# A change to a kernel

A Trainium2 kernel in raw Bass. Each change is traced through the code before it is run; then its result is given, and at the end why.

## The inputs

From the reference program:

~~~python
kernel_name = 'mk_perceiver_d2_seqx_r2_6d8007'
~~~

The reference program's inputs, by name, type and shape:

~~~text
x: float32 [32, 32, 512]
ctx_1024: float32 [32, 257, 512]
L0_xattn_Wq: float32 [512, 512]
L0_xattn_bq: float32 [512]
L0_xattn_Wk: float32 [512, 512]
L0_xattn_bk: float32 [512]
L0_xattn_Wv: float32 [512, 512]
L0_xattn_bv: float32 [512]
L0_attn_ln_gamma: float32 [512]
L0_attn_ln_beta: float32 [512]
L0_attn_w_qkv: float32 [3072, 512]
L0_attn_w_out: float32 [512, 1024]
L0_attn_b_out: float32 [512]
L0_ffn_gate_w: float32 [16, 512]
L0_ffn_gate_bias: float32 [16]
L0_ffn_w1: float32 [16, 256, 512]
L0_ffn_w2: float32 [16, 512, 256]
L0_ffn_w3: float32 [16, 256, 512]
L0_ffn_ws1: float32 [256, 512]
L0_ffn_ws2: float32 [512, 256]
L0_ffn_ws3: float32 [256, 512]
L1_xattn_W_Q: float32 [512, 512]
L1_xattn_b_Q: float32 [512]
L1_xattn_W_K: float32 [512, 512]
L1_xattn_b_K: float32 [512]
L1_xattn_W_V: float32 [512, 512]
L1_xattn_b_V: float32 [512]
L1_xattn_W_O: float32 [512, 512]
L1_xattn_b_O: float32 [512]
L1_attn_wq: float32 [512, 64]
L1_attn_wk: float32 [512, 64]
L1_attn_wv: float32 [512, 64]
L1_attn_fcq_w: float32 [64, 1024]
L1_attn_fcq_b: float32 [1024]
L1_attn_fck_w: float32 [64, 1024]
L1_attn_fck_b: float32 [1024]
L1_attn_fcv_w: float32 [64, 1024]
L1_attn_fcv_b: float32 [1024]
L1_attn_fco_w: float32 [1024, 512]
L1_attn_fco_b: float32 [512]
L1_ffn_w12: float32 [8, 2048, 512]
L1_ffn_w3: float32 [8, 512, 1024]
L1_ffn_gate_w: float32 [8, 512]
~~~

## The kernel

This version passes the check below. Parts that the changes do not touch are left out, as marked.

~~~python
from contextlib import ExitStack
import numpy as np
import concourse.bass as bass
from concourse import mybir
F32 = mybir.dt.float32
F32R = mybir.dt.float32r
U32 = mybir.dt.uint32
ALU = mybir.AluOpType
ACT = mybir.ActivationFunctionType
AX_X = mybir.AxisListType.X
P = 128
B, NQ, D = 32, 32, 512
# ... lines 13 to 15 left out
NT = T // P
SEQ = P // NQ
DC = D // P
HALF = 512
# ... lines 20 to 26 left out
UNIT = 6 * D
# ... lines 28 to 32 left out
F_SIZE, R_SIZE = 74 * 256, 69 * 256
# ... lines 34 to 37 left out
        self.engine, self.sem, self.done, self.turn, self.k, self.per = engine, sem, 0, 0, 0, 0
# ... lines 39 to 49 left out
class Area:
    def __init__(self, tensor, size, at=0):
        self.tensor, self.size, self.at = tensor, size, at
    def take(self, *shape):
        n = int(np.prod(shape))
        at, self.at = self.at, self.at + n + n % 2
        assert self.at <= self.size, ("arena", self.at, self.size)
        ap = self.tensor[:, at:at + n]
        if len(shape) > 1:
            names = "abcd"[:len(shape)]
            ap = ap.rearrange(f"p ({' '.join(names)}) -> p {' '.join(names)}", **dict(zip(names, shape)))
        return ap
def build(nc, d, out):
    with ExitStack() as ctx:
# ... lines 64 to 66 left out
        def sem(name):
            layer_sems.append(nc.alloc_semaphore(name=name))
            return layer_sems[-1]
        def gather_sem(name):
            return nc.alloc_semaphore(name=name)
# ... lines 72 to 89 left out
        def mm3(psum, lh, ll, rh, rl, first=True, last=True):
# ... lines 91 to 100 left out
        def layer_norm(tag, affine=None, ahead=None, keep=None):
# ... lines 102 to 106 left out
            root, var2, rstd2, offset, table = (f.take(NT) for _ in range(5))
            s_stats, s_mom, s_root, s_off = (sem(f"{tag}_{n}") for n in ("statistics", "moments", "root", "offsets"))
            s_xn, s_xa, s_turned, s_hi, s_lo, s_links = (
# ... lines 110 to 208 left out
        def split_programs(tag, weights, staging):
            s_ld = [sem(f"{tag}_weight{k}") for k in range(len(weights))]
            s_hi = [sem(f"{tag}_high{k}") for k in range(len(weights))]
            s_w = [sem(f"{tag}_split{k}") for k in range(len(weights))]
            slots = len(staging)
            def load(eng, which=range(len(weights))):
                for k in which:
                    if k >= slots:
                        eng.wait_ge(s_w[k - slots], 1)
                    eng.dma_start(staging[k % slots], weights[k][2]).then_inc(s_ld[k], 16)
# ... lines 219 to 222 left out
            def low(eng, which=range(len(weights))):
                for k in which:
                    hi, lo, _ = weights[k]
# ... lines 226 to 231 left out
        def gain_loads(eng=None):
# ... lines 233 to 238 left out
        def cross_one_head():
# ... lines 240 to 244 left out
            staging = [f.take(DC, D) for _ in range(3)]
# ... lines 246 to 265 left out
            s_mom, s_root, s_xn, s_turned, s_hi, s_lo, s_mm, s_out = (
# ... lines 267 to 270 left out
            def load_rows(eng, n, u):
                eng.dma_start(cl[u][0:SEQ, :], d["ctxLast"][bass.ds(SEQ * n, SEQ), :]).then_inc(s_cl[u], 16)
                for j in range(SEQ):
                    eng.dma_start(cn[u][j], d["ctx"][SEQ * n + j, 0:2 * P, :]
                                  .rearrange("(k p) e -> p k e", p=P)).then_inc(s_ctx[u][j], 16)
# ... lines 276 to 280 left out
            with nc.sbuf_tensor("ra_fold", [P, R_FOLD], F32R) as ra2:
# ... lines 282 to 284 left out
                with nc.Block() as block:
# ... lines 286 to 333 left out
                    def _(eng):
# ... lines 335 to 367 left out
                        for c in range(DC):
                            eng.wait_ge(s_mh, c + 1)
                            dve.tensor_tensor(m[1][:, c, :], banks[:, MB + c, :], m[0][:, c, :].bitcast(F32),
                                              ALU.subtract).then_inc(s_ml, 1)
                        for n in range(NT):
                            eng.wait_ge(s_hi, n + 1)
                            own = slice(n * P, (n + 1) * P)
                            dve.tensor_tensor(xl[:, :, own], chunks(banks[:, n % L, :]), xh[:, :, own].bitcast(F32),
                                              ALU.subtract).then_inc(s_lo, 1)
# ... lines 377 to 417 left out
            with nc.sbuf_tensor("fa_cross", [P, F_CROSS], F32) as fa2:
# ... lines 419 to 456 left out
                at = [(r.take(DC, P), r.take(DC, P)) for _ in range(2)]
# ... lines 458 to 468 left out
                with nc.Block() as block:
# ... lines 470 to 489 left out
                    def _(eng):
                        def q_tile(n, u):
                            eng.wait_ge(s_sc, SEQ * n + SEQ)
                            act.activation(qg[u], qp[:, :, bass.ts(n, P)], ACT.Copy).then_inc(s_qg, 1)
# ... lines 494 to 497 left out
                        def a_high(n, u):
                            eng.wait_ge(s_at, n + 1)
                            act.activation(at[u][0], chunks(banks[:, 6, :]), ACT.Copy).then_inc(s_ah, 1)
                        eng.sem_inc(s_exp, LEAD)
# ... lines 502 to 513 left out
                    def _(eng):
                        links = Links(eng, s_links)
                        eng.sem_inc(s_pt, LEAD)
                        eng.sem_inc(s_a, LEAD)
                        eng.sem_inc(s_al, 1)
                        eng.sem_inc(s_xa, 1)
# ... lines 520 to 534 left out
                        def a_low(n, u):
                            eng.wait_ge(s_ah, n + 1)
                            dve.tensor_tensor(at[u][1], chunks(banks[:, 6, :]), at[u][0].bitcast(F32),
                                              ALU.subtract).then_inc(s_al, 1)
# ... lines 539 to 573 left out
                    def _(eng):
                        eng.sem_inc(s_sc, 2 * SEQ)
                        eng.sem_inc(s_pv, SEQ)
# ... lines 577 to 638 left out
        def self_attention(tag, low_rank):
            scale = float(DH) ** -0.5
            HD = HH * DH
# ... lines 642 to 656 left out
            if low_rank:
                fw, rw = Area(fa, F_SIZE, f1), Area(ra, R_SIZE, R_SIZE - 4 * DC * P)
                staging = [fw.take(DC, 2 * P)]
                w64 = rw.take(DC, 2 * P), rw.take(DC, 2 * P)
                load, high, low, s_w = split_programs(f"{tag}0", [(*w64, columns(d["L1_attn_w64"]))], staging)
                layer_norm("ne", ahead=((load, high, low), (0,), (0,)))
                s_mm, s_hi, s_lo = sem(f"{tag}0_product"), sem(f"{tag}0_high"), sem(f"{tag}0_low")
# ... lines 664 to 666 left out
            def constant_loads(eng):
# ... lines 668 to 671 left out
                for dst, src in loads:
                    eng.dma_start(dst, src).then_inc(s_cl, 16)
# ... lines 674 to 687 left out
            if low_rank:
              with nc.Block() as block:
# ... lines 690 to 698 left out
                def _(eng):
                    for j, (h, k) in enumerate(jobs):
                        eng.wait_ge(s_mm, j + 1)
                        own = slice(0, DH if k else P)
                        act.activation((rqk, rv)[k][0][own, h * HALF:(h + 1) * HALF], banks[own, j, :],
                                       ACT.Copy).then_inc(s_hi, 1)
# ... lines 705 to 707 left out
                def _(eng):
                    for j, (h, k) in enumerate(jobs):
                        eng.wait_ge(s_hi, j + 1)
# ... lines 711 to 729 left out
        def half_weights(tag, low_rank, hh, HD, EC, f1, r1, rqk, rv):
# ... lines 731 to 736 left out
            tail = Area(fa, F_SIZE, F_SIZE - 4 * HD).take(4, HD)
            staging = [tail, f.take(4, HD), f.take(4, HD)]
            if low_rank:
# ... lines 740 to 742 left out
                weights = [(*wqk, d["L1_attn_fcqk"][:, heads]), (*wv, d["L1_attn_fcv"][:, heads]),
                           (*wo, d["L1_attn_fco_w"][heads, :].rearrange("(c p) n -> p c n", p=P))]
                staging = [tail[:, 0, :], tail[:, 1, :], staging[1]]
                w = (wqk, wqk, wv, wo)
            else:
# ... lines 748 to 752 left out
                weights = [(*wq, part(0)), (*wk, part(1)), (*wv, part(2)),
# ... lines 754 to 761 left out
        def half_of_heads(tag, low_rank, hh, scale, HD, EC, bo, pb, mask, ss, bqc, bkc, rqk, rv, buffers, programs,
# ... lines 763 to 771 left out
            with nc.Block() as block:
# ... lines 773 to 795 left out
                def _(eng):
                    for j, (k, e, h) in enumerate(jobs):
                        eng.wait_ge(s_mm, j + 1)
                        dst = (qt, kt)[k][:, e, h * HALF:(h + 1) * HALF]
# ... lines 800 to 831 left out
            s_passed, s_qk, s_xb, s_began, s_tr = (
# ... lines 833 to 842 left out
            def there(n):
                return not isinstance(n, int) or n < NT
            with nc.Block() as block:
# ... lines 846 to 870 left out
                def _(eng):
                    def qk_tile(n, u):
                        eng.wait_ge(s_s, n + 1)
                        act.activation(qg[u], qt[:, :, bass.ts(n, P)], ACT.Copy)
                        act.activation(kg[u], kt[:, :, bass.ts(n, P)], ACT.Copy).then_inc(s_qk, 1)
# ... lines 876 to 878 left out
                    def keep_v(n, u):
                        eng.wait_ge(s_v, n + 1 + LEAD)
                        eng.wait_ge(s_o, n + 1)
                        act.activation(vg[u], chunks(banks[:, 4 * u, :]), ACT.Copy).then_inc(s_vg, 1)
                    def o_high(n, u):
                        eng.wait_ge(s_o, n + 1 + LEAD)
                        act.activation(ot[u][0], chunks(banks[:, 4 * u + 3, :]), ACT.Copy).then_inc(s_oh, 1)
# ... lines 886 to 913 left out
                def _(eng):
                    links = Links(eng, s_links)
                    eng.sem_inc(s_xa, LEAD)
                    def shifted(n, u):
# ... lines 918 to 921 left out
                        eng.sem_inc(s_passed, 1)
# ... lines 923 to 929 left out
                        dve.tensor_tensor(by_bank(sh[u]), source, tops.unsqueeze(3).to_broadcast([P, 2, EC, NQ]),
                                          ALU.subtract).then_inc(s_sh, 1)
                    def o_low(n, u):
                        eng.wait_ge(s_oh, n + 1)
                        dve.tensor_tensor(ot[u][1], chunks(banks[:, 4 * u + 3, :]), ot[u][0].bitcast(F32),
                                          ALU.subtract).then_inc(s_ol, 1)
# ... lines 936 to 963 left out
                def _(eng):
                    eng.sem_inc(s_s, LEAD)
                    eng.sem_inc(s_v, LEAD)
                    eng.sem_inc(s_o, LEAD)
                    def scores(n, u):
                        eng.wait_ge(s_qk, n + 1)
                        eng.sem_inc(s_began, 1)
# ... lines 971 to 1015 left out
        class Plan:
            def __init__(self, layer):
# ... lines 1018 to 1024 left out
                self.first = 1 if self.shared else 0
                self.ranks = self.experts + 2 * self.first
                self.offsets = U // self.group
                self.staged = S_ = (3, 2)[layer]
                f = self.area = Area(rest, REST)
                self.xn = [f.take(D) for _ in range(NT)]
                self.staging = [f.take(3 * D) for _ in range(S_)]
                self.slot = f.take(self.choices, NT)
                self.weight = f.take(self.choices, NT)
                self.count = f.take(self.routed)
                self.offset = f.take(self.offsets, self.routed)
                E = self.experts
                self.end, self.expert = f.take(E), f.take(E)
# ... lines 1038 to 1049 stand in the diff
            gate_high, gate_low, kept = r.take(DC, P), r.take(DC, P), r.take(NT, E)
            zeros = f.take(D)
            gate, gbias = f.take(DC, P), f.take(E)
# ... lines 1053 to 1055 left out
            tri, tiles, before = plan.tri, plan.tiles, plan.before
# ... lines 1057 to 1060 left out
            choice_slot, choice_weight = f.take(K, NT, E), f.take(K, NT, E)
            slot = f.take(K, NT)
            s_ld, s_tri, s_clear, s_gate, s_mm, s_act, s_in, s_kept, s_links = (
# ... lines 1064 to 1078 left out
            def load_gate(eng, _):
                if layer == 0:
                    eng.dma_start(gbias, d["L0_ffn_gate_bias"].partition_broadcast(P)).then_inc(s_ld, 16)
                eng.wait_ge(s_clear, 1)
                eng.dma_start(gate[:, :, 0:E], d["L0_ffn_gateT" if layer == 0 else "L1_ffn_gateT"]
                              .rearrange("(c p) e -> p c e", p=P)).then_inc(s_ld, 16)
# ... lines 1085 to 1089 left out
            def gate_highs(eng, which):
                if which:
                    eng.wait_ge(s_ld, 32 if layer == 0 else 16)
                    act.activation(gate_high, gate, ACT.Copy).then_inc(s_gate, 1)
            def gate_lows(eng, _):
# ... lines 1095 to 1109 left out
                pool.tensor_tensor(gate_low, gate, gate_high.bitcast(F32), ALU.subtract).then_inc(s_gate, 1)
            layer_norm(norm, ahead=((load_gate, gate_highs, gate_lows), (0,), (0,)), keep=plan.xn)
            with nc.Block() as block:
# ... lines 1113 to 1116 left out
                def _(eng):
                    eng.wait_ge(s_mm, 1)
                    act.activation(logits[0:E].rearrange("e (h t) -> e h t", h=NHALF), banks[0:E, 4:4 + NHALF, :],
                                   ACT.Copy).then_inc(s_act, 1)
# ... lines 1121 to 1128 left out
                def _(eng):
# ... lines 1130 to 1142 left out
                    else:
# ... lines 1144 to 1146 left out
                        dve.tensor_tensor(t1, sel, mx.unsqueeze(2).to_broadcast([P, NT, E]),
                                          ALU.subtract).then_inc(s_in, 1)
                    compare(links, sel, E, rank)
                    dve.tensor_scalar(kept, rank, float(K), None, ALU.is_lt).then_inc(s_kept, 1)
# ... lines 1151 to 1202 left out
        def experts(tag, plan, w, to=None):
            STAGED = plan.staged
            U, R, K, FIRST_TILES = plan.units, plan.slots, plan.choices, plan.shared // 2
            E, J = plan.experts, plan.routed
            units = U * plan.ranks
            y_dram = nc.dram_tensor(f"{tag}_y_scratch", [plan.routed * P, D], F32, kind="Internal").ap()
            tiles = ([("shared", t) for t in range(FIRST_TILES)] + [("routed", j) for j in range(plan.routed)]
                     + [("shared", t) for t in range(FIRST_TILES, plan.shared)])
            TILES = len(tiles)
# ... lines 1212 to 1214 left out
            r = Area(rest_r, REST_R)
            hh_, hl = ([r.take(P) for _ in range(2)] for _ in range(2))
            if not plan.shared:
                f = Area(rest, REST)
            t = Area(rest, REST, f.at) if plan.shared else plan.area
# ... lines 1220 to 1222 left out
            xt, ys = ([f.take(D) for _ in range(2)] for _ in range(2))
            gh, gl = ([r.take(DC, P) for _ in range(2)] for _ in range(2))
            s_rows, s_stored = ([sem(f"{tag}_{n}{u}") for u in range(2)] for n in ("rows", "stored"))
# ... lines 1226 to 1231 stand in the diff
            s_got = [gather_sem(f"{tag}_y_rows{m}") for m in range(K * 2)]
            sum_links = Links(dve, sem(f"{tag}_sum_links"))
            free = [g for g in range(plan.groups) if not plan.shared or g != (plan.ranks - 1) % plan.groups]
            yt = list(plan.xn) if plan.shared else []
            for g in free:
                a = Area(tail, R * UNIT, g * plan.group * UNIT)
                yt += [a.take(D) for _ in range(plan.group * UNIT // D)]
# ... lines 1239 to 1246 stand in the diff
            def shared_before(i):
                return sum(kind == "shared" for kind, _ in tiles[:i])
            def y_rows(m):
                k, t = divmod(m, NT)
                pool.indirect_dma_start(yt[m], None, y_dram, bass.IndirectOffsetOnAxis(
                    ap=plan.slot.bitcast(U32)[:, k, t:t + 1], axis=0)).then_inc(s_got[m // QUARTER], 16)
            def add_rows(eng, which):
                for m in which:
                    k, t = divmod(m, NT)
                    if m % QUARTER == 0:
                        eng.wait_ge(s_got[m // QUARTER], 16 * QUARTER)
                    ins = dve.scalar_tensor_tensor(x[:, t, :], yt[m], plan.weight[:, k, t:t + 1], x[:, t, :],
# ... lines 1259 to 1261 left out
            late = [m for half in range(2) for k in range(K)
# ... lines 1263 to 1265 left out
                    eng.wait_ge(s_stored[u], 16 * ((plan.routed + 1 - u) // 2))
            with nc.Block() as block:
# ... lines 1268 to 1279 stand in the diff
                        for half in range(2):
                            eng.wait_ge(sum_links.sem, (half + 1) * K)
# ... lines 1282 to 1285 left out
                def _(eng):
                    for t in range(NT):
# ... lines 1288 to 1301 stand in the diff
                            if q == 0 or at is None:
                                at = eng.value_load(plan.end.bitcast(U32)[0:1, e - plan.first:e - plan.first + 1], min_val=0,
# ... lines 1304 to 1312 stand in the diff
                    for m in late:
                        y_rows(m)
                @block.scalar
# ... lines 1316 to 1323 stand in the diff
                    def rows_high(j):
                        if j < plan.routed:
                            eng.wait_ge(s_turned, j + 1)
                            act.activation(gh[j % 2], chunks(banks[:, XB, :]), ACT.Copy).then_inc(s_xh, 1)
                            load_rows(j + 2)
                    def keep_y(i):
                        kind, j = tiles[i]
                        if kind == "routed":
                            eng.wait_ge(s_y, U * i + 2 * U)
                            if j >= 2:
                                eng.wait_ge(s_stored[j % 2], 16 * (j // 2))
# ... lines 1335 to 1350 stand in the diff
                            eng.wait_ge(s_h, n + 1)
# ... lines 1352 to 1362 stand in the diff
                def _(eng):
                    def weights_low(n):
# ... lines 1365 to 1371 stand in the diff
                        square = [P, E, E]
                        links.link(dve.tensor_tensor(pairs, nonempty.unsqueeze(1).to_broadcast(square), plan.tri, ALU.mult))
                        dve.tensor_tensor(end, plan.before, plan.tiles, ALU.add)
# ... lines 1375 to 1377 left out
                        links.link(dve.tensor_tensor(pairs, pairs, nonempty.unsqueeze(1).to_broadcast(square), ALU.mult))
                        wide = chosen.rearrange("p j e -> p (j e)")[:, 0:E * E].rearrange("p (r e) -> p r e", r=E)
# ... lines 1380 to 1385 stand in the diff
                        links.link(dve.tensor_scalar(some, plan.ids, number[:, 0:1], float(J), ALU.is_equal, ALU.mult))
                        links.link(dve.tensor_tensor(rank_end, rank_end, some, ALU.add))
                        links.link(dve.tensor_scalar(rank_end, rank_end, float(FIRST_TILES), float(U), ALU.add, ALU.mult))
                        dve.tensor_copy(plan.end.bitcast(U32), rank_end)
# ... lines 1390 to 1396 left out
                        links.link(dve.tensor_scalar(number, tile_rank, float(plan.first), float(U), ALU.add, ALU.mult))
                        dve.tensor_copy(plan.count.bitcast(U32), number)
                        links.link(dve.tensor_tensor(tile_end, tile_rank.unsqueeze(2).to_broadcast(shape),
                                                     plan.ids.unsqueeze(1).to_broadcast(shape), ALU.is_equal))
                        for h in range(plan.offsets):
# ... lines 1402 to 1404 left out
                            links.link(dve.tensor_copy(plan.offset.bitcast(U32)[:, h, :], number))
                        eng.sem_inc(s_tables, 1)
                    def rows_low(j):
                        eng.wait_ge(s_xh, j + 1)
                        dve.tensor_tensor(gl[j % 2], chunks(banks[:, XB, :]), gh[j % 2].bitcast(F32),
                                          ALU.subtract).then_inc(s_xl, 1)
                    def add_shared(i):
                        kind, t = tiles[i]
# ... lines 1413 to 1425 stand in the diff
                    for i, (kind, j) in enumerate(tiles):
                        for q in range(U):
                            n, b = U * i + q, q % 2
# ... lines 1429 to 1432 left out
                            if q == U - 2 and i + 1 < TILES and tiles[i + 1][0] == "routed":
                                rows_low(tiles[i + 1][1])
                            eng.wait_ge(s_ht, n + 1)
                            if n >= 2:
                                eng.wait_ge(s_y, U + n - 1)
                            dve.tensor_copy(hh_[b], banks[:, TB + b, 0:P]).then_inc(s_hh, 1)
                            eng.wait_ge(s_hh, n + 1)
                            dve.tensor_tensor(hl[b], banks[:, TB + b, 0:P], hh_[b].bitcast(F32),
# ... lines 1441 to 1447 stand in the diff
                    add_rows(eng, late)
                    if plan.layer == 0:
# ... lines 1450 to 1452 left out
                def _(eng):
                    eng.sem_inc(s_y, U)
# ... lines 1455 to 1462 left out
                    class Weights:
                        def __init__(self, i):
# ... lines 1465 to 1478 stand in the diff
                            if isinstance(base, int):
                                return weights[:, base + start:base + start + n]
                            return weights[:, bass.ds(base + start, n)]
                    def up(i, q, wt, which):
                        kind, j = tiles[i]
                        n = U * i + q
                        if 0 in which:
                            if q == 0 and kind == "routed":
# ... lines 1487 to 1494 stand in the diff
                            else:
                                tok = slice(j * P, (j + 1) * P)
                                a, b = xh[:, c, tok], xl[:, c, tok]
                            ins = mm3(banks[:, HB + q % 2, 0:2 * P], a, b, wt.part(q, 0, 2 * P * c, 2 * P),
                                      wt.part(q, 1, 2 * P * c, 2 * P), c == 0, c == DC - 1)
                        if DC - 1 in which:
                            ins.then_inc(s_h, 1)
# ... lines 1502 to 1506 left out
                    def down(i, q, wt):
                        eng.wait_ge(s_hl, U * i + q + 1)
                        if q == 0 and i >= 2:
                            if tiles[i - 2][0] == "routed":
                                eng.wait_ge(s_kept, routed_before(i - 1))
                            else:
                                eng.wait_ge(s_added, shared_before(i - 1))
# ... lines 1514 to 1523 stand in the diff
                            if q == U - 2 and i + 1 < TILES and tiles[i + 1][0] == "routed":
                                turn(tiles[i + 1][1])
                            following = None
# ... lines 1527 to 1535 stand in the diff
                                down(i, q, wt)
# ... lines 1537 to 1547 stand in the diff
            f, r = Area(fa, F_SIZE), Area(ra, R_SIZE)
            qt, bvb, bob = f.take(DC, T), f.take(D), f.take(D)
            bqc, bkc, bvc = f.take(DC), f.take(DC), f.take(DC)
# ... lines 1551 to 1553 left out
            f2 = f.at
            staging = [f.take(DC, D) for _ in range(3)]
            lastT = f.take(DC, B)
            wk, wv, wo = ((r.take(DC, D), r.take(DC, D)) for _ in range(3))
            r2 = r.at
            wq = r.take(DC, D), r.take(DC, D)
            load, high, low, s_w = split_programs("xb", [
# ... lines 1561 to 1565 left out
            s_ld = [sem(f"xb_ctx{u}") for u in range(2)]
# ... lines 1567 to 1569 left out
            with nc.Block() as block:
                @block.sync
                def _(eng):
                    for dst, src in ((bqc, d["L1_xattn_b_Q"]),
# ... lines 1574 to 1578 left out
                        eng.dma_start(dst, src).then_inc(s_b, 16)
                    load(eng, (3,))
                    eng.wait_ge(s_zero, 1)
                    for u in range(2):
                        eng.dma_start(stg[u][:, :, 0:S], d["ctxT"][u]).then_inc(s_ld[u], 16)
# ... lines 1584 to 1653 left out
            s_passed, s_began = sem("xb_passed"), sem("xb_scores_began")
            SC = 2
            T0, T1 = 6, 7
            with nc.Block() as block:
                @block.sync
                def _(eng):
                    with eng.Fori(0, B // 2 - 1) as i:
                        for u in range(2):
                            n = 2 * i + u + 2
                            eng.wait_ge(s_cl, n + 1)
                            eng.dma_start(stg[u][:, :, 0:S], d["ctxT"][n]).then_inc(s_ld[u], 16)
                @block.gpsimd
                def _(eng):
                    eng.sem_inc(s_cl, LEAD)
                    def ctx_low(n, u):
                        eng.wait_ge(s_ch, n + 1)
                        pool.tensor_tensor(cx[u][1], stg[u], cx[u][0].bitcast(F32), ALU.subtract).then_inc(s_cl, 1)
                    def step(m, u, after):
# ... lines 1672 to 1680 left out
                        eng.sem_inc(s_norm, 1)
# ... lines 1682 to 1692 left out
                def _(eng):
                    def ctx_high(half, n, u):
                        eng.wait_ge(s_ld[u], 16 * half + 16)
                        if not (isinstance(n, int) and n < LEAD):
                            eng.wait_ge(s_vp, 2 * n)
                        act.activation(cx[u][0], stg[u], ACT.Copy).then_inc(s_ch, 1)
# ... lines 1699 to 1711 left out
                    def keep_p(n):
                        eng.wait_ge(s_t, 2 * n + 1)
                        act.activation(pt[:, 0, :], banks[:, T0, :], ACT.Copy).then_inc(s_ta, 1)
# ... lines 1715 to 1723 left out
                    def tile_out(g):
                        eng.wait_ge(s_o, SEQ * g + (SEQ + 1))
                        eng.wait_ge(s_y, g + 1)
                        act.activation(oh, ot, ACT.Copy).then_inc(s_oh, 1)
                    eng.sem_inc(s_ta, 1)
# ... lines 1729 to 1740 left out
                def _(eng):
# ... lines 1742 to 1755 left out
                    def step(g, j, after):
# ... lines 1757 to 1769 left out
                        eng.sem_inc(s_passed, 1)
                        o = banks[:, T1, 0:P].rearrange("p (i q) -> p i q", i=DC)
                        dve.tensor_tensor(ot[:, :, NQ * j:NQ * j + NQ], o, o_last, ALU.add).then_inc(s_o, 1)
                    def tile_out(g):
                        eng.wait_ge(s_oh, g + 1)
                        dve.tensor_tensor(ol, ot, oh.bitcast(F32), ALU.subtract).then_inc(s_ol, 1)
# ... lines 1776 to 1779 left out
                    eng.sem_inc(s_x, 1)
                    eng.sem_inc(s_o, 1)
                    eng.sem_inc(s_ol1, 1)
# ... lines 1783 to 1795 left out
                def _(eng):
                    eng.sem_inc(s_vp, 2)
                    eng.sem_inc(s_y, 1)
                    eng.sem_inc(s_sc, LEAD)
                    eng.sem_inc(s_pv, LEAD)
# ... lines 1801 to 1822 left out
                    def scores(m, u):
# ... lines 1824 to 1827 left out
                        eng.sem_inc(s_began, 1)
# ... lines 1829 to 1888 left out
        for part in ("AB", "C", "DE", "F"):
            if not set(part) & set(d.get("stages", "ABCDEF")):
                continue
            with ExitStack() as stack:
                def area(name, shape, dt=F32):
# ... lines 1894 to 1899 stand in the diff
                    w = d["L0_units" if part == "C" else "L1_units"]
                    with ExitStack() as opening:
                        xh, xl = ((stack if part == "C" else opening).enter_context(
                            nc.sbuf_tensor(f"{name}_{part}", [P, DC, T], F32R)) for name in ("xh", "xl"))
                        temps = opening.enter_context(nc.sbuf_tensor(f"temps_{part}", [P, TEMPS], F32))
                        temps_r = opening.enter_context(nc.sbuf_tensor(f"temps_r_{part}", [P, TEMPS_R], F32R))
                        routing("ra" if part == "C" else "rb", plan, "nc" if part == "C" else "nf", w)
                    with nc.sbuf_tensor(f"weights_{part}", [P, plan.slots * UNIT], F32R) as weights:
                        pass
                    tail = area("tail", [P, plan.slots * UNIT])
                    experts("ea" if part == "C" else "eb", plan, w, None if part == "C" else stored)
                    if part == "C":
                        free_semaphores()
                else:
                    xh, xl = (area(name, [P, DC, T], F32R) for name in ("xh", "xl"))
                    fa, na = area("fa", [P, F_SIZE]), area("na", [P, N_SIZE])
# ... lines 1916 to 1919 left out
                    ra = area("ra", [P, R_SIZE], F32R)
# ... lines 1921 to 1933 left out
def layouts(i):
    def t(w):
        return np.swapaxes(w, -1, -2)
    def units(up1, up2, down):
        def up(w):
            return w.reshape(-1, P, DC, P).transpose(0, 3, 2, 1)
# ... lines 1940 to 1986 left out
~~~

## The check

Each version is built for the chip and then run in the instruction-level simulator with its race detector on. The run must end, and the outputs must be finite and agree with the reference within bounds. A version can fail by a data race, a semaphore race, a deadlock, NaN or inf, wrong values, a read of memory that it has not written, or a refusal by the build. The simulator fills memory that was never written with NaN and refuses most reads of bytes that still belong to an earlier tile.

## Change 1, to the kernel above

~~~diff
--- before.py
+++ after.py
@@ -1038,12 +1038,26 @@
                 self.tiles, self.before, self.tri, self.ids = f.take(E), f.take(E), f.take(E, E), f.take(E)
                 self.numbers, self.rank_offset = f.take(self.routed), f.take(self.offsets, E + 3)
                 self.small = f.take(64)
+                self.preloaded = self.first * U
                 self.s_ld = [sem(f"e{layer}_loaded{b}") for b in range(S_)]
+                self.s_fill = [sem(f"e{layer}_filled{n}") for n in range(self.preloaded, self.slots)]
                 self.s_zeroed, self.s_scattered = gather_sem(f"e{layer}_zeroed"), gather_sem(f"e{layer}_scattered")
                 self.sorted = nc.dram_tensor(f"e{layer}_sorted", [self.routed * P, D], F32, kind="Internal").ap()
+            def place(self, n):
+                e, q = divmod(n, self.units)
+                return (e * self.offsets + q // self.group) % self.groups * self.group * UNIT + q % self.group * UNIT
+            def raw(self, n, into=None):
+                if n < self.preloaded:
+                    return self.staging[n], self.s_ld[n], 16
+                if n < self.slots:
+                    at = self.place(n) + 3 * D
+                    there = weights[:, at:at + 3 * D].bitcast(F32) if into is None else into[:, at:at + 3 * D]
+                    return there, self.s_fill[n - self.preloaded], 16
+                b, k = (n - self.slots) % self.staged, (n - self.slots) // self.staged
+                return self.staging[b], self.s_ld[b], 16 * (k + 1 + (b < self.preloaded))
             def load_unit(self, eng, w, n, expert):
-                b = n % self.staged
-                eng.dma_start(self.staging[b], w[expert * self.units + n % self.units]).then_inc(self.s_ld[b], 16)
+                dst, s_landed, _ = self.raw(n, tail)
+                eng.dma_start(dst, w[expert * self.units + n % self.units]).then_inc(s_landed, 16)
         def routing(tag, plan, norm, w):
             layer, E, K, J = plan.layer, plan.experts, plan.choices, plan.routed
             f, r = Area(temps, TEMPS), Area(temps_r, TEMPS_R)
@@ -1226,6 +1240,8 @@
             (s_hi, s_split, s_h, s_sg, s_hf, s_ht, s_hh, s_hl, s_y, s_kept, s_added, s_began, s_turned, s_xh, s_xl, s_links) = (
                 sem(f"{tag}_{n}") for n in ("w_high", "w_split", "h_products", "silu", "h", "h_turned", "h_high", "h_low", "y",
                                             "y_kept", "y_added", "began", "turned", "x_high", "x_low", "pool_links"))
+            START, SHIFT = (U, -1) if plan.shared else (6, 6)
+            s_ready = sem(f"{tag}_weights_ready")
             s_pair, s_tables, s_table_links = (sem(f"{tag}_{n}") for n in ("pool_high", "tables", "table_links"))
             HB, YB, XB, TB = 0, 2, 4, 6
             QUARTER = NT // 2
@@ -1239,8 +1255,7 @@
             yt = yt[:K * NT]
             assert len(yt) == K * NT
             def ring(n):
-                e, q = divmod(n, U)
-                at = (e * plan.offsets + q // plan.group) % plan.groups * plan.group * UNIT + q % plan.group * UNIT
+                at = plan.place(n)
                 return weights[:, at:at + 3 * D], weights[:, at + 3 * D:at + UNIT]
             def routed_before(i):
                 return sum(kind == "routed" for kind, _ in tiles[:i])
@@ -1268,12 +1283,14 @@
                 @block.sync
                 def _(eng):
                     eng.wait_ge(s_tables, 1)
-                    for n in range(plan.first * U, units):
+                    for n in range(plan.preloaded, units):
                         r = n // U - plan.first
                         if n % U == 0 and r < E:
                             e = eng.value_load(plan.expert.bitcast(U32)[0:1, r:r + 1], min_val=0, max_val=E - 1)
-                        if n >= STAGED:
+                        if n >= R + STAGED:
                             eng.wait_ge(s_split, n - STAGED + 1)
+                        elif n >= R and n - R < plan.preloaded:
+                            eng.wait_ge(s_split, n - R + 1)
                         plan.load_unit(eng, w, n, e if r < E else E)
                     if to is not None:
                         s_out = sem("x_stored")
@@ -1288,14 +1305,15 @@
                         for k in range(K):
                             pool.indirect_dma_start(plan.sorted, bass.IndirectOffsetOnAxis(
                                 ap=plan.slot.bitcast(U32)[:, k, t:t + 1], axis=0), plan.xn[t], None).then_inc(plan.s_scattered, 16)
-                    eng.wait_ge(s_tables, 1)
+                    eng.wait_ge(s_tables, 2)
                     eng.wait_ge(s_split, R)
                     eng.sem_inc(s_began, 1)
                     at = None
                     for n in range(R, units):
                         e, q = divmod(n - R, U)
                         hi, lo = ring(n)
-                        eng.wait_ge(plan.s_ld[n % STAGED], 16 * (n // STAGED + 1))
+                        raw, s_landed, count = plan.raw(n)
+                        eng.wait_ge(s_landed, count)
                         if plan.shared and e == 0:
                             eng.wait_ge(s_y, U * FIRST_TILES + q + 1)
                         else:
@@ -1304,9 +1322,9 @@
                                                     max_val=U * TILES)
                             eng.wait_ge(s_y, at + (q + 1))
                         eng.sem_inc(s_began, 1)
-                        pool.tensor_copy(hi, plan.staging[n % STAGED]).then_inc(s_pair, 1)
+                        pool.tensor_copy(hi, raw).then_inc(s_pair, 1)
                         eng.wait_ge(s_pair, n - R + 1)
-                        pool.tensor_tensor(lo, plan.staging[n % STAGED], hi.bitcast(F32), ALU.subtract).then_inc(s_split, 1)
+                        pool.tensor_tensor(lo, raw, hi.bitcast(F32), ALU.subtract).then_inc(s_split, 1)
                     wait_stored(eng)
                     if not plan.shared:
                         eng.wait_ge(s_y, U * TILES + U)
@@ -1316,8 +1334,9 @@
                 def _(eng):
                     def weights_high(n):
                         if n < R:
-                            eng.wait_ge(plan.s_ld[n % STAGED], 16 * (n // STAGED + 1))
-                            act.activation(ring(n)[0], plan.staging[n % STAGED], ACT.Copy).then_inc(s_hi, 1)
+                            raw, s_landed, count = plan.raw(n)
+                            eng.wait_ge(s_landed, count)
+                            act.activation(ring(n)[0], raw, ACT.Copy).then_inc(s_hi, 1)
                     def load_rows(j):
                         if j < plan.routed:
                             eng.dma_start(xt[j % 2], plan.sorted[j * P:(j + 1) * P, :]).then_inc(s_rows[j % 2], 16)
@@ -1335,16 +1354,27 @@
                             act.activation(ys[j % 2], banks[:, YB + i % 2, :], ACT.Copy).then_inc(s_kept, 1)
                             eng.wait_ge(s_kept, j + 1)
                             eng.dma_start(y_dram.rearrange("(j p) d -> j p d", p=P)[j], ys[j % 2]).then_inc(s_stored[j % 2], 16)
+                    def count(i):
+                        kind, j = tiles[i]
+                        if kind == "shared":
+                            return U * (0 if j < FIRST_TILES else plan.ranks - 1)
+                        return eng.value_load(plan.count.bitcast(U32)[0:1, j:j + 1], min_val=0, max_val=U * (plan.ranks - 1))
+                    def ready(q, needed):
+                        eng.wait_ge(s_split, needed + (q + 1))
+                        eng.sem_inc(s_ready, 1)
+                    def first_rows():
+                        eng.wait_ge(s_tables, 2)
+                        eng.wait_ge(plan.s_scattered, 16 * K * NT)
+                        load_rows(0)
+                        load_rows(1)
                     act.activation(table[:, 0:1], epst[:], ACT.Silu)
-                    start = 2 if plan.shared else R
-                    for n in range(start):
+                    for n in range(START):
                         weights_high(n)
-                    eng.wait_ge(s_tables, 1)
-                    eng.wait_ge(plan.s_scattered, 16 * K * NT)
-                    load_rows(0)
-                    load_rows(1)
                     if not plan.shared:
+                        first_rows()
                         rows_high(0)
+                    needed = count(0)
+                    ready(0, needed)
                     for i, (kind, j) in enumerate(tiles):
                         for q in range(U):
                             n = U * i + q
@@ -1352,11 +1382,21 @@
                             if n >= 2:
                                 eng.wait_ge(s_hf, n - 1)
                             act.activation(sg[q % 2], banks[:, HB + q % 2, 0:P], ACT.Silu).then_inc(s_sg, 1)
+                            if q < U - 1:
+                                ready(q + 1, needed)
+                            elif i + 1 < TILES:
+                                ready(0, ahead)
+                            if START <= n + SHIFT < R:
+                                weights_high(n + SHIFT)
                             if q == U - 2 and i + 1 < TILES and tiles[i + 1][0] == "routed":
+                                if plan.shared and tiles[i + 1][1] == 0:
+                                    first_rows()
                                 rows_high(tiles[i + 1][1])
                             if q == 0 and i:
                                 keep_y(i - 1)
-                            weights_high(n + start)
+                            if q == U - 2 and i + 1 < TILES:
+                                ahead = count(i + 1)
+                        needed = ahead
                     keep_y(TILES - 1)
                     wait_stored(eng)
                 @block.vector
@@ -1365,7 +1405,7 @@
                         if n < R:
                             eng.wait_ge(s_hi, n + 1)
                             hi, lo = ring(n)
-                            dve.tensor_tensor(lo, plan.staging[n % STAGED], hi.bitcast(F32), ALU.subtract).then_inc(s_split, 1)
+                            dve.tensor_tensor(lo, plan.raw(n)[0], hi.bitcast(F32), ALU.subtract).then_inc(s_split, 1)
                     def tables(eng):
                         links = Links(eng, s_table_links)
                         links.link(dve.tensor_scalar(nonempty, plan.tiles, 0.0, None, ALU.is_gt))
@@ -1380,6 +1420,7 @@
                         links.link(dve.tensor_tensor(wide, pairs, plan.ids.unsqueeze(1).to_broadcast(square), ALU.mult))
                         links.link(dve.reduce_sum(some, wide, AX_X))
                         links.link(dve.tensor_copy(plan.expert.bitcast(U32), some))
+                        eng.sem_inc(s_tables, 1)
                         links.link(dve.tensor_tensor(wide, pairs, end.unsqueeze(1).to_broadcast(square), ALU.mult))
                         dve.reduce_sum(rank_end, wide, AX_X)
                         links.link(dve.reduce_sum(number[:, 0:1], nonempty, AX_X))
@@ -1413,13 +1454,12 @@
                         if kind == "shared":
                             eng.wait_ge(s_y, U * i + 2 * U)
                             dve.tensor_tensor(x[:, t, :], banks[:, YB + i % 2, :], x[:, t, :], ALU.add).then_inc(s_added, 1)
-                    start = 2 if plan.shared else R
                     if plan.shared:
-                        for n in range(start):
+                        for n in range(START):
                             weights_low(n)
                     tables(eng)
                     if not plan.shared:
-                        for n in range(start):
+                        for n in range(START):
                             weights_low(n)
                     if not plan.shared:
                         rows_low(0)
@@ -1441,7 +1481,8 @@
                                               ALU.subtract).then_inc(s_hl, 1)
                             if q == 0 and i:
                                 add_shared(i - 1)
-                            weights_low(n + start)
+                            if START <= n + SHIFT < R:
+                                weights_low(n + SHIFT)
                     add_shared(TILES - 1)
                     if plan.shared:
                         eng.wait_ge(s_added, plan.shared)
@@ -1465,14 +1506,13 @@
                             kind, j = tiles[i]
                             if kind == "shared":
                                 e = 0 if j < FIRST_TILES else plan.ranks - 1
-                                self.count = U * e
                                 self.at = [(e * plan.offsets + h) % plan.groups * plan.group * UNIT for h in range(plan.offsets)]
                             else:
-                                self.count = eng.value_load(plan.count.bitcast(U32)[0:1, j:j + 1], min_val=0,
-                                                            max_val=U * (plan.ranks - 1))
-                                self.at = [eng.value_load(plan.offset.bitcast(U32)[0:1, h, j:j + 1], min_val=0,
-                                                          max_val=(plan.groups - 1) * plan.group * UNIT)
-                                           for h in range(plan.offsets)]
+                                self.at, self.tile = [], j
+                        def load(self):
+                            if len(self.at) < plan.offsets:
+                                self.at.append(eng.value_load(plan.offset.bitcast(U32)[0:1, len(self.at), self.tile:self.tile + 1],
+                                                              min_val=0, max_val=(plan.groups - 1) * plan.group * UNIT))
                         def part(self, q, low, at, n):
                             base = self.at[q // plan.group]
                             start = q % plan.group * UNIT + low * 3 * D + at
@@ -1487,8 +1527,7 @@
                                 eng.wait_ge(s_xl, j + 1)
                             if n >= 2:
                                 eng.wait_ge(s_hf, n - 1)
-                            eng.wait_ge(s_split, wt.count + (q + 1))
-                            eng.sem_inc(s_began, 1)
+                            eng.wait_ge(s_ready, n + 1)
                         for c in which:
                             if kind == "routed":
                                 a, b = gh[j % 2][:, c, :], gl[j % 2][:, c, :]
@@ -1514,10 +1553,12 @@
                         ins = mm3(banks[:, YB + i % 2, :], hh_[q % 2], hl[q % 2], wt.part(q, 0, 2 * D, D),
                                   wt.part(q, 1, 2 * D, D), q == 0, q == U - 1)
                         ins.then_inc(s_y, 1)
+                    wt = Weights(0)
                     if not plan.shared:
-                        eng.wait_ge(s_tables, 1)
+                        eng.wait_ge(s_tables, 2)
+                        for _ in range(plan.offsets):
+                            wt.load()
                         turn(0)
-                    wt = Weights(0)
                     up(0, 0, wt, range(DC))
                     for i, (kind, j) in enumerate(tiles):
                         for q in range(U):
@@ -1527,9 +1568,6 @@
                             if q < U - 1:
                                 following = (i, q + 1, wt)
                             elif i + 1 < TILES:
-                                if i + 1 == FIRST_TILES:
-                                    eng.wait_ge(s_tables, 1)
-                                ahead = Weights(i + 1)
                                 following = (i + 1, 0, ahead)
                             if kind == "routed" and following and tiles[following[0]][0] == "shared":
                                 turn_h(U * i + q, q)
@@ -1537,11 +1575,18 @@
                                 up(*following, range(DC))
                                 continue
                             if following:
-                                up(*following, range(0, 2))
+                                up(*following, range(0, 1))
                             turn_h(U * i + q, q)
                             if following:
-                                up(*following, range(2, DC))
+                                up(*following, range(1, DC))
                             down(i, q, wt)
+                            if i + 1 < TILES:
+                                if q == 0:
+                                    ahead = Weights(i + 1)
+                                if q in range(U // 2 - 1, U // 2 - 1 + plan.offsets):
+                                    if i + 1 == FIRST_TILES:
+                                        eng.wait_ge(s_tables, 2)
+                                    ahead.load()
                         wt = ahead
         def cross_heads():
             scale = float(XD) ** -0.5
@@ -1894,6 +1939,7 @@
                     return stack.enter_context(nc.sbuf_tensor(f"{name}_{part}", shape, dt))
                 if part in ("C", "F"):
                     REST = (48, 35)[part == "F"] * 256
+                    tail = None
                     rest, rest_r = area("rest", [P, REST]), area("rest_r", [P, REST_R], F32R)
                     plan = Plan(0 if part == "C" else 1)
                     na = plan.small
~~~

### Trace

1. Hunks in order.
- `Plan`: `preloaded`, semaphores `s_fill` (one per unit from `preloaded` to `slots`), `place`, `raw`; `load_unit` writes to `raw(n, tail)`.
- `experts`: `START, SHIFT`, new `s_ready`; `ring` uses `place`.
- Sync: loop start and `s_split` waits.
- Pool: `s_tables` 2, reads `raw`, waits on `s_landed`.
- ACT: `weights_high` through `raw`; new `count`, `ready`, `first_rows`; weight steps moved.
- DVE: `weights_low` in place; an extra `s_tables` increment after `plan.expert`; new step placement.
- PE: `Weights.load` piecewise, `s_ready` for `s_split`, chunk split 1+3 instead of 2+2.
- `tail = None` before the Plan.

2. Names. `tail` and `weights` are locals of `build`, reached by closure. During `routing`, `tail` is None, but the sync loop now starts at `plan.preloaded`, so routing's loads should be n < `preloaded`, where `raw` returns `self.staging[n]` and never touches `into`. The calls themselves are left out; the old start `plan.first * U` equals `preloaded`. In `weights_high` the name `count` is local, so the function `count` survives in the outer scope.

3. Raw bytes in the ring. `raw` for n < R is `[at, at+3D)` with `at = place(n) + 3 * D`, exactly the low half of `ring(n)`. The DMA writes it through `tail`; ACT reads it through `weights[...].bitcast(F32)`. Same bytes? `weights` is opened and closed, and `tail` is opened immediately with the same `[P, plan.slots * UNIT]`, so the allocation repeats; the late `yt` buffers already rely on this alias. Writer: sync DMA, 16 on that unit's own `s_fill`. ACT waits 16, writes high, increments `s_hi`. DVE waits `s_hi` n+1 and computes `lo = raw - hi` with out equal to in0: exact overlap, fp32, elementwise, two SBUF inputs over the same partitions. DVE has no 2-port mode for `tensor_tensor`, as the Trainium skill's VectorE page states, so element order is preserved. Closed.

4. Staging reuse. For n ≥ R, b = (n-R) % staged. Layer 0, staged 3: n=R reuses staging 0, filled by unit 0, and sync waits `s_split` ≥ 1. A buffer with b ≥ `preloaded` is empty on its first use and needs no wait. n = R+3 waits `s_split` ≥ R+1, the conversion of unit R. Landed counts: n=R gives k=0, plus one preload, 32; an unpreloaded b gives 16; layer 1 has `preloaded` 0, so n=R gives 16. Each later load follows the previous user's split, which followed its landing, so increments of two DMAs on one semaphore never mix.

5. `s_tables`. The first increment follows `links.link(dve.tensor_copy(plan.expert...))`; sync reads only `plan.expert` after 1. Pool reads `plan.end`, ACT `plan.count`, PE `plan.offset`: do all wait for 2? Pool does at the top. ACT does in `first_rows`; in layer 0 that runs at tile 3, q = U-2, ahead of `count(4)` in the same step; in layer 1 before `count(0)`. PE waits 2 before its first routed `load()`. Closed.

6. `ready` counting. `ready(0, needed)` makes 1; step n makes n+2 after its silu. PE's `up` for n waits n+1. `up(n+1)` thus needs silu(n), which needs `up(n)` complete and `s_hf` n-1. PE issued `up(n)` in its previous step, and hf(n-2) does not depend on `up(n+1)`. No cycle. Only ACT increments `s_ready`, after its `s_split` wait, so PE inherits that order.

7. Can `ready` block ACT before a high it must itself issue? Layer 0, four first tiles: needed 0, START = U units are ready at once. Units U, U+1, ... come at steps U+1, U+2. At the last step of tile 3 (n=4U-1) unit U is needed; highs through n-2 = 4U-3 are issued, enough for U ≥ 2. A routed tile j has compact rank at most j, so the need grows by at most U per tile, the same pace as the issue. Layer 1: step n needs unit at most n+1, while highs through n+5 precede. DVE's lows follow the same schedule. From R on, Pool begins after `s_split` R.

8. Last routed tile. `ready(0, ahead)` there needs unit U*(ranks-1), and Pool may wait for that tile's `s_y`. PE in this branch runs `turn_h` and `down` before `up(*following)`, and `down` needs nothing from ACT beyond the silu already issued. Pool proceeds. Elsewhere, PE itself waited for the same split before `down(i, q)`, so moving the wait to ACT adds only `keep_y(i-1)` behind it. On PE that is needed only by `down` of tile i+1. Closed.

9. `first_rows` now sits at tile 3. PE's `turn(0)` at (3, U-2) waits for these rows; ACT reaches it after silu of that step, whose `up` was issued earlier, and after `ready(U-1)`, already met. Scatter and tables come from Pool and DVE independently. Question: `t = Area(rest, REST, f.at)` overlays later `f.take` buffers; does `xt` overwrite table temporaries? `s_tables` 2 closes it. `sg` is now written without a prior tables or scatter wait in layer 0. Its allocation is left out, so nothing printed shows an overlap.

10. `Weights.load`. Layer 0: `free` uses `(plan.ranks - 1) % plan.groups` as one group, hence offsets 1; loading happens at q = U//2-1, before q = U-1 needs it. Layer 1 finishes at U//2-2+offsets, in time for offsets ≤ U//2; its group size is left out. `ahead` is created at q=0, and the `continue` branch only precedes a shared tile, whose `at` is preset.

11. PE split 1+3. `0 in which` and `DC - 1 in which` still hold once each; accumulation begins at c=0 in bank HB + q%2, and the transposes use TB banks. Removed PE `s_began` increments: Pool still increments it, and no printed line waits on it.

12. Forecast: the riskiest accesses are the raw weights in the low half of the ring, closed by `s_fill` then `s_hi`, and the early `sg` write, whose placement is unseen. No printed line yields a fault, so a pass is expected.

Verdict before the run: it passes the check (chance of passing: 76 in 100).

### Result

The version read memory that it had not written, or went out of bounds.

~~~text
RuntimeError: Attempt to read data for sbuf tensor weights_C (id: 28) accessed memory that's potentially conflicting with
  - tail_C (line 1939, 
~~~

## Trying a fix

The message names a read through `weights_C` of bytes that conflict with `tail_C`; it is cut after line 1939, the `area` allocation, so the reading instruction is not named. `load_unit` calls `self.raw(n, tail)`, so each unit from `preloaded` to `slots` lands in the low half of its ring place as a write of `tail`. `weights_high` and `weights_low` then call `raw(n)` with no `into` and read those bytes as `weights[:, at:at + 3 * D].bitcast(F32)`. Semaphore order is sound, but the bytes still belong to `tail_C`: step 3 took the shared address as sufficient. The `there` line set this off. Both readers need the tensor that the DMA wrote. Changing `raw` mends both at once and leaves raw F32 writes out of the F32R tensor that feeds the matmuls. The late `yt` buffers already use `tail` for writing and reading.

~~~diff
--- before.py
+++ after.py
@@ -1047,15 +1047,14 @@
                 e, q = divmod(n, self.units)
                 return (e * self.offsets + q // self.group) % self.groups * self.group * UNIT + q % self.group * UNIT
-            def raw(self, n, into=None):
+            def raw(self, n):
                 if n < self.preloaded:
                     return self.staging[n], self.s_ld[n], 16
                 if n < self.slots:
                     at = self.place(n) + 3 * D
-                    there = weights[:, at:at + 3 * D].bitcast(F32) if into is None else into[:, at:at + 3 * D]
-                    return there, self.s_fill[n - self.preloaded], 16
+                    return tail[:, at:at + 3 * D], self.s_fill[n - self.preloaded], 16
                 b, k = (n - self.slots) % self.staged, (n - self.slots) // self.staged
                 return self.staging[b], self.s_ld[b], 16 * (k + 1 + (b < self.preloaded))
             def load_unit(self, eng, w, n, expert):
-                dst, s_landed, _ = self.raw(n, tail)
+                dst, s_landed, _ = self.raw(n)
                 eng.dma_start(dst, w[expert * self.units + n % self.units]).then_inc(s_landed, 16)
         def routing(tag, plan, norm, w):
~~~

Every raw read now uses the tensor its DMA wrote. The DVE then writes `lo` through `weights`, so the matmuls read bytes that `weights` wrote last. Routing should ask only for preloaded units, which never touch the `None` in `tail`. No space or semaphore is added. The subtraction names two tensors over exactly the same bytes, but its element order is unchanged. The early `sg` write in layer 0, whose placement is left out, could still hide a second fault; a pass is likelier. Chance of passing: 79 in 100.

The patched version was refused by the build.

~~~text
DOES NOT COMPILE: (TensorTensor: I-24914)Source Kernel "kernel:"File "kernel.py",line 1407 [INTERNAL_ERROR] [NCC_IBIR228] State buffer allocation failed: total size of tensors that need to be allocated in state buffer to execute I-24914 exceeds state buffer per-partition capacity.
Total accessed bytes per partition: 294920
Tensor details:
tail_F: 147456 Bytes per Partition and total of: 18874368 Bytes in SB
weights_F: 147456 Bytes per Partition and total of: 18874368 Bytes in SB
weights_F: 147456 Bytes per Partition and total of: 18874368 Bytes in SB
SB partition size: 229376
[cut]
~~~

### A second try, on top of the first

The first cause was not disproved, but its patch fell short: the build refused it before any run. `raw` through `tail` made the subtraction at line 1407, in `weights_low`, name both aliases. Each is counted whole: 2 × 147456 = 294912 bytes, with 8 more making 294920, against 229376. Equal addresses bring no discount, and `weights_high` names the same pair. No instruction may name both, while landed bytes must be read through `tail`. So each raw unit needs a bounce: ACT copies it from `tail` into a `staging` buffer, in `rest`, and the high and low steps read that. The counts are then at most 147456 + 49152 = 196608. Landing through `weights` instead would put unrounded F32 writes into a matmul tensor. The bounce needs a semaphore on ACT, and buffer reuse must wait for `s_split`.

~~~diff
--- before.py
+++ after.py
@@ -1047,4 +1047,6 @@
                 e, q = divmod(n, self.units)
                 return (e * self.offsets + q // self.group) % self.groups * self.group * UNIT + q % self.group * UNIT
+            def held(self, n):
+                return self.staging[n if n < self.preloaded else (n - self.slots) % self.staged]
             def raw(self, n):
                 if n < self.preloaded:
@@ -1241,5 +1243,5 @@
                                             "y_kept", "y_added", "began", "turned", "x_high", "x_low", "pool_links"))
             START, SHIFT = (U, -1) if plan.shared else (6, 6)
-            s_ready = sem(f"{tag}_weights_ready")
+            s_ready, s_bounced = sem(f"{tag}_weights_ready"), sem(f"{tag}_bounced")
             s_pair, s_tables, s_table_links = (sem(f"{tag}_{n}") for n in ("pool_high", "tables", "table_links"))
             HB, YB, XB, TB = 0, 2, 4, 6
@@ -1287,8 +1289,6 @@
                         if n % U == 0 and r < E:
                             e = eng.value_load(plan.expert.bitcast(U32)[0:1, r:r + 1], min_val=0, max_val=E - 1)
-                        if n >= R + STAGED:
+                        if n >= R:
                             eng.wait_ge(s_split, n - STAGED + 1)
-                        elif n >= R and n - R < plan.preloaded:
-                            eng.wait_ge(s_split, n - R + 1)
                         plan.load_unit(eng, w, n, e if r < E else E)
                     if to is not None:
@@ -1336,5 +1336,9 @@
                             raw, s_landed, count = plan.raw(n)
                             eng.wait_ge(s_landed, count)
-                            act.activation(ring(n)[0], raw, ACT.Copy).then_inc(s_hi, 1)
+                            if n >= plan.preloaded:
+                                eng.wait_ge(s_split, max(plan.preloaded, n - STAGED + 1))
+                                act.activation(plan.held(n), raw, ACT.Copy).then_inc(s_bounced, 1)
+                                eng.wait_ge(s_bounced, n - plan.preloaded + 1)
+                            act.activation(ring(n)[0], plan.held(n), ACT.Copy).then_inc(s_hi, 1)
                     def load_rows(j):
                         if j < plan.routed:
@@ -1405,5 +1409,5 @@
                             eng.wait_ge(s_hi, n + 1)
                             hi, lo = ring(n)
-                            dve.tensor_tensor(lo, plan.raw(n)[0], hi.bitcast(F32), ALU.subtract).then_inc(s_split, 1)
+                            dve.tensor_tensor(lo, plan.held(n), hi.bitcast(F32), ALU.subtract).then_inc(s_split, 1)
                     def tables(eng):
                         links = Links(eng, s_table_links)
~~~

No compute instruction names both aliases now. Unit n takes the buffer of unit n - STAGED, so one `s_split` count guards both the bounces and the loads from R on; loads into the ring stay ungated. In layer 1 the high of step n needs only lows issued by step n - 2, so no cycle appears. Landing counts are unchanged and one semaphore is added. The unseen placement of the early `sg` write remains the main risk. Chance of passing: 77 in 100.

The patched version passed the check.

The bounce cures the fault for the check; it was not run on a chip. It keeps ring loads early but gives up some of the change's early staging loads: every n >= `R` waits for `s_split`, where some had no wait. "No instruction may name both" holds only at these sizes, since the build sums them. "at most 147456 + 49152" pairs `tail_F` with part C's `rest`; part C's `tail` size is not printed, so for part C the bound rests on left-out lines. "Unit n takes the buffer of unit n - STAGED" need not hold for the first bounced units of layer 0, where the buffer depends on the unprinted `slots`; `max(plan.preloaded, ...)` guards those. "So each raw unit needs a bounce" is stronger than the runs show, since landing the units through `weights` was not tried.

## Why change 1 failed

The check's text says that most reads of bytes that still belong to an earlier tile are refused. The message shows how that applies here: bytes that the DMA wrote under the name `tail` still belonged to `tail_C` when they were read through `weights_C`. In the earlier passing kernel the alias also existed, but raw units stayed in `staging`; the ring was written and read through `weights`, and `yt` through `tail`.

The refusal of the first try shows a second rule, from the build: the full sizes of all tensors that one instruction names are summed against one partition, even where their addresses coincide. The failing version kept inside it because the high and low steps of those units read and wrote through `weights` alone; but the DMA had written the raw bytes through `tail`, and reading them through `weights` is what broke the ownership rule. A repair has to meet both. The bounce does, because one ACT copy names `tail` and `staging`, and the next names `staging` and `weights`.

In the failing version ACT already waited for 16 on `s_fill`, and the Trainium skill's DMA page says that the full 16 means all data landed. If the addresses coincide, as intended, a chip would likely read the right bytes there too.

On a chip. Only the checker objects to this; by the code and the pages no harm to the result on a chip follows (not run).

The trace in hindsight. Step 3 went wrong. It noted that the DMA writes "through `tail`" and ACT reads through `weights[...].bitcast(F32)`, then asked only "Same bytes?" and closed on equal addresses. Equal addresses were the condition for the fault, not its answer. The precedent cited, "the late `yt` buffers already rely on this alias", does not carry over: `y_rows` writes `yt[m]` and `add_rows` reads `yt[m]`, both under one name. Setting `self.raw(n, tail)` beside `plan.raw(n)` would have shown the two names before the run.

Step 12 repeats the slip by closing the raw access with `s_fill` and `s_hi`, which order the access but do not change its owner. The early `sg` write that it also feared brought no failure in the patched version.

Step 10's "hence offsets 1" is an inference from the `free` formula, since the group size is not printed, and the four first tiles in step 7 are not printed. Step 8's "adds only `keep_y(i-1)` behind it" is too narrow: in the diff `weights_high`, `first_rows` and `rows_high` also stand behind `ready` on ACT. None of these caused the failure. The counts in steps 4, 6 and 11 hold.

The first try made a related slip: it saw that the subtraction would name two tensors over the same bytes, yet weighed only element order and not their summed sizes.

To carry over. Where a change sends data through one of two SBUF tensors laid over the same bytes, check that each read uses the name that wrote those bytes, and that no instruction names tensors whose full sizes together exceed a partition; matching addresses and a closed semaphore chain satisfy neither check.
